# A change to a kernel

A Trainium2 kernel in Tile for eight cores. Each change is traced through the code before it is run; then its result is given, and at the end why.

## The inputs

From the reference program:

~~~python
kernel_name = 'mk_audio_tower_d1_tok_audfeat2048_r4_898000'
~~~

The reference program's inputs, by name, type and shape, before any split over the cores:

~~~text
x: bfloat16 [64, 750, 1]
L0_tok_W: bfloat16 [512, 128]
L0_tok_b: bfloat16 [512]
L0_attn_Wq: bfloat16 [512, 2048]
L0_attn_bq: bfloat16 [2048]
L0_attn_Wk: bfloat16 [512, 2048]
L0_attn_bk: bfloat16 [2048]
L0_attn_Wv: bfloat16 [512, 2048]
L0_attn_bv: bfloat16 [2048]
L0_attn_Wo: bfloat16 [2048, 512]
L0_attn_bo: bfloat16 [512]
L0_ffn_gate_w: bfloat16 [2816, 512]
L0_ffn_down_w: bfloat16 [512, 1408]
L0_ffn_gate_norm_w: bfloat16 [512]
L0_ffn_down_norm_w: bfloat16 [1408]
~~~

## The kernel

This version passes the check below.

~~~python
import concourse.bass as bass
from concourse import mybir
BF = mybir.dt.bfloat16
F16 = mybir.dt.float16
F32 = mybir.dt.float32
ALU = mybir.AluOpType
ACT = mybir.ActivationFunctionType
AX = mybir.AxisListType
AXES = ("core_a", "core_b", "hbm")
NB = 8
T = 10
D = 512
H = 16
INTER = 1408
GC = 352
DC = 64
NEG = -1.0e30
SCALE = 1.0 / (128.0 ** 0.5)
M16 = 1536.0
EPS = 1e-5
def input_shard_spec():
    return {
        "x": (AXES, None, None),
        "L0_attn_Wq": (None, AXES),
        "L0_attn_Wk": (None, AXES),
        "L0_attn_Wv": (None, AXES),
        "L0_attn_bv": (AXES,),
        "L0_attn_Wo": (AXES, None),
        "L0_ffn_gate_w": (AXES, None),
        "L0_ffn_down_w": (AXES, None),
    }
def kernel(tc, ins, outs):
    nc = tc.nc
    ET = mybir.EngineType
    with (
        tc.sbuf_pool(name="sb", bufs=1) as sb,
        tc.psum_pool(name="pf", bufs=1) as pf,
        tc.psum_pool(name="ps", bufs=4) as ps,
        tc.manual_schedule(engines={ET.PE, ET.Activation, ET.DVE, ET.Pool}),
    ):
        body(tc, nc, ins, outs, sb, pf, ps)
def body(tc, nc, ins, outs, sb, pf, ps):
    vec, act, pe, pool = nc.vector, nc.scalar, nc.tensor, nc.gpsimd
    out = outs[0].rearrange("b t d -> (b t) d")
    def bank(shape, dt=F32):
        return ps.tile(shape, dt, name="bank", tag="bank")
    def tile(shape, dt, name):
        return sb.tile(shape, dt, name=name)
    def row(name):
        return ins[name].rearrange("(o n) -> o n", o=1)
    def mm(o, lhsT, rhs, start, stop=True):
        pe.matmul(o, lhsT, rhs, start=start, stop=stop, skip_group_check=True)
    x8 = tile([NB, 750], BF, "x8")
    W = tile([128, 4, 129], BF, "W")
    brow = tile([1, 512], BF, "brow")
    wq = tile([128, 4, 256], BF, "wq")
    wk = tile([128, 4, 256], BF, "wk")
    gw = tile([88, 4, 512], BF, "gw")
    dw = tile([64, INTER], BF, "dw")
    wv = tile([128, 4, 256], BF, "wv")
    wo = tile([128, 2, 512], BF, "wo")
    cbq = tile([2, 8, 256], BF, "cbq")
    cbk = tile([2, 8, 256], BF, "cbk")
    cv4 = tile([128, 2, 4], BF, "cv4")
    nc.vector.memset(cv4[:], 0.0)
    borow = tile([1, 512], BF, "borow")
    g1 = tile([96, 512], BF, "g1")
    g2r = tile([1, INTER], BF, "g2r")
    ld = nc.sync.dma_start
    ld(out=W[:, :, 0:128], in_=ins["L0_tok_W"].rearrange("(c d) p -> d c p", d=128))
    ld(out=W[:, :, 128:129], in_=ins["L0_tok_b"].rearrange("(c d o) -> d c o", d=128, o=1))
    ld(out=x8[:], in_=ins["x"].rearrange("b s o -> b (s o)"))
    ld(out=wq[:], in_=ins["L0_attn_Wq"].rearrange("(c d) n -> d c n", d=128))
    ld(out=brow[:], in_=row("L0_tok_b"))
    ld(out=gw[:], in_=ins["L0_ffn_gate_w"].rearrange("(r p) k -> p r k", p=88))
    ld(out=wk[:], in_=ins["L0_attn_Wk"].rearrange("(c d) n -> d c n", d=128))
    ld(out=wv[:], in_=ins["L0_attn_Wv"].rearrange("(c d) n -> d c n", d=128))
    ld(out=wo[:], in_=ins["L0_attn_Wo"].rearrange("(h d) n -> d h n", d=128))
    ld(out=cbq[1:2], in_=ins["L0_attn_bq"].rearrange("(o r n) -> o r n", o=1, r=8))
    ld(out=cbk[1:2], in_=ins["L0_attn_bk"].rearrange("(o r n) -> o r n", o=1, r=8))
    ld(out=cv4[:].rearrange("p h j -> p (h j)")[:, 1:8:6], in_=ins["L0_attn_bv"].rearrange("(h d) -> d h", d=128))
    ld(out=borow[:], in_=row("L0_attn_bo"))
    ld(out=g2r[:], in_=row("L0_ffn_down_norm_w"))
    act.preload_act_table(ACT.Exp)
    fillsrc = tile([128, 512], BF, "fillsrc")
    vec.memset(fillsrc[:], 0.0)
    mean_w = tile([128, 128], BF, "mean_w")
    vec.memset(mean_w[:], 1.0 / 512.0)
    ones = tile([1, 128], BF, "ones")
    vec.memset(ones[:], 1.0)
    ones32 = tile([128, 128], F32, "ones32")
    vec.memset(ones32[:], 1.0)
    wsum = tile([128, 3], F32, "wsum")
    vec.memset(wsum[:], 0.0)
    PT96 = tile([128, 3, 32], BF, "PT96")
    vec.memset(PT96[:], 0.0)
    PT80 = tile([128, 96], BF, "PT80")
    vec.memset(PT80[:], 0.0)
    st2 = tile([96, 2], F32, "st2")
    vec.memset(st2[:], 1.0)
    m16 = tile([128, 1], F32, "m16")
    vec.memset(m16[:], M16)
    nm16 = tile([128, 1], F32, "nm16")
    vec.memset(nm16[:], -M16)
    UT = [tile([128, 4, 96], BF, "UT%d" % i) for i in range(4)]
    for u in UT:
        vec.memset(u[:, :, 90:96], 0.0)
    wT = tile([32, 96], BF, "wT")
    vec.memset(wT[:, 90:96], 0.0)
    irep = tile([96, 32], F32, "irep")
    Pblk = tile([96, 3, 128], BF, "Pblk")
    vec.memset(Pblk[:], 0.0)
    ident = tile([128, 128], BF, "ident")
    pool.memset(ident[:], 1.0)
    pool.affine_select(out=ident[:], in_=ident[:], pattern=[[-1, 128]], compare_op=ALU.is_equal,
                       fill=0.0, base=0, channel_multiplier=1)
    dTp = pf.tile([128, 11, DC], BF, name="dTp")
    L = [pf.tile([96, 8, 32], F32, name="L%d" % i) for i in range(2)]
    h2 = pf.tile([96, 512], F32, name="h2")
    def warm(b, n):
        b = b[:] if len(b.shape) == 2 else b[:].rearrange("p h t -> p (h t)")
        for _ in range(n):
            mm(b, mean_w[:, 0:96], fillsrc[:, 0:b.shape[1]], True)
    Mq = tile([128, 256], BF, "Mq")
    Mk = tile([128, 256], BF, "Mk")
    cqrow = tile([1, 256], BF, "cqrow")
    ckrow = tile([1, 256], BF, "ckrow")
    Mqall = tile([128, 8, 256], BF, "Mqall")
    Mkall = tile([128, 8, 256], BF, "Mkall")
    wsgall = tile([128, 8, 2], F32, "wsgall")
    wsdall = tile([128, 8, 1], F32, "wsdall")
    Mvo = [tile([128, 512], BF, "Mvo%d" % i) for i in range(2)]
    Mvoall = [tile([128, 8, 512], BF, "Mvoall%d" % i) for i in range(2)]
    E4 = tile([4, 512], BF, "E4")
    Eall = tile([32, 512], BF, "Eall")
    gT = [tile([128, 4, 176], BF, "gT%d" % i) for i in range(2)]
    gall = [tile([128, 8, 4, 176], BF, "gall%d" % i) for i in range(2)]
    dT = tile([128, 11, DC], BF, "dT")
    dall = tile([128, 8, 11, DC], BF, "dall")
    fin = [tile([80, 256], BF, "fin%d" % i) for i in range(2)]
    finall = [tile([80, 8, 256], BF, "finall%d" % i) for i in range(2)]
    shared = [Mqall[:], Mkall[:], cbq[0:1], cbk[0:1], wsgall[:], wsdall[:], Mvoall[0][:], Mvoall[1][:], Eall[:],
              gall[0][:], gall[1][:], dall[:], finall[0][:], finall[1][:]]
    with tc.collective(replica_groups=[list(range(8))], shared_outs=shared, sems=len(shared)) as cc:
        used = []
        def gather(dst, src, pat="R p f -> S p R f"):
            i = len(used)
            used.append(i)
            inc = cc.remote_dma_broadcast_einops(dst, src, remote_sem=cc.sems[i], repeat=pat)
            return lambda: cc.wait_inc(cc.sems[i], inc, acquire=[dst])
        phalf = tile([128, 1], F32, "phalf")
        pool.memset(phalf[:], 0.5)
        mhalf = tile([128, 1], F32, "mhalf")
        pool.memset(mhalf[:], -0.5)
        mone = tile([128, 1], F32, "mone")
        pool.memset(mone[:], -1.0)
        w32 = tile([96, 8, 2, 2], BF, "w32")
        pool.memset(w32[:], 1.0)
        ident16 = tile([128, 128], F16, "ident16")
        pool.tensor_copy(ident16[:], ident[:])
        repl = tile([32, 3, 32], BF, "repl")
        pool.tensor_copy(repl[:], ident[0:32, 0:32].unsqueeze(1).to_broadcast([32, 3, 32]))
        mask0 = tile([32, 32], BF, "mask0")
        pool.memset(mask0[:], NEG)
        for k in range(T):
            pool.affine_select(out=mask0[:], in_=mask0[:], pattern=[[-1, 32]], compare_op=ALU.not_equal,
                               fill=0.0, base=-3 * k, channel_multiplier=1)
        maskh = tile([32, 8, 32], BF, "maskh")
        pool.tensor_copy(maskh[:], mask0[:].unsqueeze(1).to_broadcast([32, 8, 32]))
        bones = tile([96, 3, 32], BF, "bones")
        pool.memset(bones[:], 1.0)
        pool.affine_select(out=bones[:], in_=bones[:], pattern=[[-32, 3], [0, 32]], compare_op=ALU.is_ge,
                           fill=0.0, base=0, channel_multiplier=1)
        pool.affine_select(out=bones[:], in_=bones[:], pattern=[[32, 3], [0, 32]], compare_op=ALU.is_ge,
                           fill=0.0, base=31, channel_multiplier=-1)
        warm(h2, 5)
        mps = bank([128, 129])
        for c in range(4):
            mm(mps[:], mean_w[:], W[:, c, :], c == 0, c == 3)
        Wc = tile([128, 4, 129], BF, "Wc")
        vec.tensor_tensor(out=Wc[:], in0=W[:], in1=mps[:].unsqueeze(1).to_broadcast([128, 4, 129]), op=ALU.subtract)
        wtp = bank([128, 4, 128], BF)
        for c in range(4):
            pe.transpose(wtp[:, c, :], W[:, c, 0:128], ident[:])
        WT = tile([128, 512], BF, "WT")
        act.copy(WT[:], wtp[:].rearrange("p c d -> p (c d)"))
        xt = bank([128, T, NB], BF)
        for n in range(T):
            pe.transpose(xt[:, n, :], x8[:, 64 * n:64 * n + 128], ident[0:NB, 0:NB])
        vec.tensor_copy(PT96[:, 0:2, 0:30].rearrange("p g (n b) -> p g n b", b=3),
                        xt[:, :, 0:6].rearrange("p n (g b) -> p g n b", g=2))
        vec.tensor_copy(PT96[:, 2, 0:30].rearrange("p (n b) -> p n b", b=3)[:, :, 0:2], xt[:, :, 6:8])
        act.copy(PT80[:, 0:80].rearrange("p (b n) -> p n b", b=NB), xt[:])
        warm(h2, 1)
        vec.tensor_reduce(out=irep[:], in_=ident[0:96, 0:96].rearrange("p (g j) -> p j g", g=3), axis=AX.X, op=ALU.add)
        mq = bank([128, 256])
        for c in range(4):
            mm(mq[:], Wc[:, c, 0:128], wq[:, c, :], c == 0, c == 3)
        vec.tensor_copy(Mq[:], mq[:])
        wait_Mq = gather(Mqall[:], Mq[:])
        mm(h2[:], PT96[:].rearrange("p g t -> p (g t)"), WT[:], True, False)
        mm(h2[:], ones[:, 0:96], brow[:], False)
        gabs = tile([88, 2, 512], BF, "gabs")
        act.activation(out=gabs[:], in_=gw[:, 0:2, :], func=ACT.Abs, accum_out=wsum[0:88, 0:1])
        cqp = bank([1, 256])
        for c in range(4):
            mm(cqp[:], Wc[:, c, 128:129], wq[:, c, :], c == 0)
        act.copy(cqrow[:], cqp[:])
        wait_cq = gather(cbq[0:1], cqrow[:])
        act.activation(out=gabs[:], in_=gw[:, 2:4, :], func=ACT.Abs, accum_out=wsum[0:88, 1:2])
        st = tile([96, 6], F32, "st")
        vec.bn_stats(out=st[:], in_=h2[:])
        mv1 = tile([96, 2], F32, "mv1")
        vec.bn_aggr(out=mv1[:], in_=st[:])
        vec.tensor_scalar(out=mv1[:, 1:2], in0=mv1[:, 1:2], scalar1=EPS, scalar2=None, op0=ALU.add)
        pool.tensor_tensor(out=st2[:, 0:1], in0=mv1[:, 1:2], in1=mhalf[0:96, :], op=ALU.pow)
        rstd = st2[:, 0:1]
        mk = bank([128, 256])
        for c in range(4):
            mm(mk[:], Wc[:, c, 0:128], wk[:, c, :], c == 0, c == 3)
        vec.tensor_copy(Mk[:], mk[:])
        wait_wsg = gather(wsgall[:], wsum[:, 0:2])
        wait_Mk = gather(Mkall[:], Mk[:])
        pool.memset(dw[:, 0:1], 0.0)
        ld(out=dw[:], in_=ins["L0_ffn_down_w"][:, :])
        ld(out=g1[:], in_=row("L0_ffn_gate_norm_w").to_broadcast([96, 512]))
        ptok = bank([96, 128], BF)
        pe.transpose(ptok[:], PT96[:].rearrange("p g t -> p (g t)"), ident[:])
        ckp = bank([1, 256])
        for c in range(4):
            mm(ckp[:], Wc[:, c, 128:129], wk[:, c, :], c == 0)
        act.copy(ckrow[:], ckp[:])
        wait_ck = gather(cbk[0:1], ckrow[:])
        Pn = tile([96, 128], BF, "Pn")
        vec.tensor_scalar(out=Pn[:], in0=ptok[:], scalar1=rstd, scalar2=None, op0=ALU.mult)
        st2b = tile([96, 2], BF, "st2b")
        vec.tensor_copy(st2b[:], st2[:])
        mvT = tile([128, 2, 128], BF, "mvT")
        def mv_mm(h):
            mv = bank([128, 129])
            for c in range(4):
                mm(mv[:], wv[:, c, 128 * h:128 * h + 128], Wc[:, c, :], c == 0, c == 3)
            act.copy(mvT[:, h, :], mv[:, 0:128])
            act.copy(cv4[:, h, 2 * h:2 * h + 1], mv[:, 128:129])
        mv_mm(0)
        pnp = bank([128, 96], BF)
        pe.transpose(pnp[:], Pn[:], ident[0:96, 0:96])
        PnT = tile([128, 90], BF, "PnT")
        vec.tensor_copy(PnT[:].rearrange("p (g t) -> p g t", g=3), pnp[:].rearrange("p (g t) -> p g t", g=3)[:, :, 0:30])
        r2p = bank([2, 96], BF)
        pe.transpose(r2p[:], st2b[:], ident[0:96, 0:96])
        R2 = tile([2, 90], BF, "R2")
        vec.tensor_copy(R2[:].rearrange("p (g t) -> p g t", g=3), r2p[:].rearrange("p (g t) -> p g t", g=3)[:, :, 0:30])
        mv_mm(1)
        wait_Mvo = []
        for h in range(2):
            mo = bank([128, 512])
            mm(mo[:], mvT[:, h, :], wo[:, h, :], True)
            act.copy(Mvo[h][:], mo[:])
            wait_Mvo.append(gather(Mvoall[h][:], Mvo[h][:]))
        dg = tile([96, 32], BF, "dg")
        vec.tensor_scalar(out=dg[:], in0=irep[:], scalar1=rstd, scalar2=None, op0=ALU.mult)
        for g in range(3):
            vec.tensor_copy(Pblk[32 * g:32 * g + 32, g, :], Pn[32 * g:32 * g + 32, :])
        def mean_abs(wait, allt, n, name):
            wait()
            sp = bank([128, allt.shape[1] * allt.shape[2]])
            pe.matmul(sp[:], ones32[:], allt[:].rearrange("p r j -> p (r j)"), start=True, stop=True)
            junk = tile([128, allt.shape[1] * allt.shape[2]], F32, name + "j")
            m = tile([128, 1], F32, name + "m")
            act.activation(out=junk[:], in_=sp[:], func=ACT.Identity, scale=1.0 / n, accum_out=m[:])
            inv = tile([128, 1], F32, name + "i")
            pool.tensor_scalar(out=m[:], in0=m[:], scalar1=EPS, scalar2=None, op0=ALU.max)
            pool.tensor_tensor(out=inv[:], in0=m[:], in1=mone[:], op=ALU.pow)
            return m, inv
        wmg, wig = mean_abs(wait_wsg, wsgall, 2.0 * INTER * D, "g")
        gq = tile([88, 4, 512], F16, "gq")
        for j in range(2):
            pool.tensor_scalar(out=gq[:, 2 * j:2 * j + 2, :], in0=gw[:, 2 * j:2 * j + 2, :], scalar1=wig[0:88, :], scalar2=M16,
                               op0=ALU.mult, op1=ALU.add)
        for i in range(2):
            mm(L[i][:], repl[:].rearrange("p g j -> p (g j)"), maskh[:], True, False)
        warm(h2, 2)
        wait_Mq()
        Q = tile([128, 3, 160, 3], BF, "Q")
        K = tile([128, 2, 8, 90], BF, "K")
        Qv = Q[:].rearrange("p g (n k) b -> p k (g n) b", k=16)
        qb = [bank([128, 4, 90]) for _ in range(4)]
        for blk in range(16):
            mm(qb[blk // 4][:, blk % 4, :], Mqall[:, blk // 2, 128 * (blk % 2):128 * (blk % 2) + 128], PnT[:], blk % 4 == 0, False)
        wait_cq()
        for blk in range(16):
            o = 128 * (blk % 2)
            mm(qb[blk // 4][:, blk % 4, :], cbq[:, blk // 2, o:o + 128], R2[:], False)
        for b4 in range(4):
            src = qb[b4][:].rearrange("p k (m b) -> p k m b", b=3)
            (vec.tensor_copy, act.copy)[b4 % 2](Qv[:, 4 * b4:4 * b4 + 4], src)
        wait_Mk()
        kb = [bank([128, 4, 90]) for _ in range(4)]
        for part in range(2):
            if part == 1:
                wait_ck()
            for b4 in range(4):
                i = b4 // 2
                for k in range(4):
                    r = 4 * (b4 % 2) + k
                    if part == 0:
                        mm(kb[b4][:, k, :], Mkall[:, r, 128 * i:128 * i + 128], PnT[:], k == 0, False)
                    else:
                        mm(kb[b4][:, k, :], cbk[:, r, 128 * i:128 * i + 128], R2[:], False)
        for b4 in range(4):
            e = (vec.tensor_copy, act.copy, act.copy, act.copy)[b4]
            e(K[:, b4 // 2, 4 * (b4 % 2):4 * (b4 % 2) + 4, :], kb[b4][:])
        for i in range(2):
            for r in range(8):
                h = 2 * r + i
                for g in range(3):
                    mm(L[i][32 * g:32 * g + 30, r, 0:30], Q[:, g, h * T:h * T + T, :].rearrange("p t b -> p (t b)"),
                       K[:, i, r, 30 * g:30 * g + 30], False)
        mx = tile([96, 2, 8], F32, "mx")
        Ds = [tile([96, 4, 32], F32, "Ds%d" % i) for i in range(4)]
        Ex = [tile([96, 4, 32], BF, "Ex%d" % i) for i in range(4)]
        sm = tile([96, 2, 8], F32, "sm")
        A = [tile([96, 4, 32], BF, "A%d" % i) for i in range(4)]
        AT = [tile([96, 4, 32], BF, "AT%d" % i) for i in range(4)]
        wtmp = tile([96, 2, 8, 32], F32, "wtmp")
        wred = tile([96, 2, 8], F32, "wred")
        rbc = tile([96, 32], BF, "rbc")
        ub = [None] * 4
        wait_g = [None, None]
        vt, ac = vec.tensor_copy, act.copy
        def sl(ch):
            return ch // 2, slice(4 * (ch % 2), 4 * (ch % 2) + 4)
        def s_exp(ch):
            i, s = sl(ch)
            vec.tensor_reduce(out=mx[:, i, s], in_=L[i][:, s, :], axis=AX.X, op=ALU.max)
            vec.tensor_tensor(out=Ds[ch][:], in0=L[i][:, s, :], in1=mx[:, i, s].unsqueeze(2).to_broadcast([96, 4, 32]), op=ALU.subtract)
            act.activation(out=Ex[ch][:], in_=Ds[ch][:], func=ACT.Exp, scale=SCALE)
        def s_norm(ch):
            i, s = sl(ch)
            vec.tensor_reduce(out=sm[:, i, s], in_=Ex[ch][:], axis=AX.X, op=ALU.add)
            vec.reciprocal(out=sm[:, i, s], in_=sm[:, i, s])
            (pool if ch < 3 else vec).tensor_tensor(out=A[ch][:], in0=Ex[ch][:], op=ALU.mult,
                                                    in1=sm[:, i, s].unsqueeze(2).to_broadcast([96, 4, 32]))
        def s_t(ch):
            vec.transpose(out=AT[ch][:].rearrange("p h t -> p (h t)"), in_=A[ch][:].rearrange("p h t -> p (h t)"))
        def s_w(ch):
            i, s = sl(ch)
            pool.tensor_tensor(out=wtmp[:, i, s], in0=A[ch][:], in1=rbc[:].unsqueeze(1).to_broadcast([96, 4, 32]), op=ALU.mult)
        def u_mm(ch):
            ub[ch] = bank([128, 3, 4, 30])
            for g in range(3):
                mm(ub[ch][:, g], Pblk[:, g, :], AT[ch][:, :, 0:30].rearrange("p h (n b) -> p h b n", b=3), g == 0)
        def u_ev(ch, parts):
            lo = 0
            for e, n in parts:
                e(UT[ch][:, lo:lo + n, 0:90].rearrange("p h (g j) -> p h g j", g=3),
                  ub[ch][:, :, lo:lo + n, :].rearrange("p g h j -> p h g j"))
                lo += n
        def o_mm(ch):
            i, s = sl(ch)
            for k in range(4):
                mm(h2[:], UT[ch][:, k, :], Mvoall[i][:, s.start + k, :], False, False)
        def gate_t(j):
            tp = bank([128, 4, 2, 88], F16)
            for kc in range(4):
                for r in range(2):
                    pe.transpose(tp[:, kc, r, :], gq[:, 2 * j + r, kc * 128:kc * 128 + 128], ident16[0:88, 0:88])
            act.activation(out=gT[j][:], in_=tp[:].rearrange("p a r n -> p a (r n)"), func=ACT.Sign, bias=nm16[:])
            wait_g[j] = gather(gall[j][:], gT[j][:], "R p c f -> S p R c f")
        e4 = bank([4, 512])
        for h in range(2):
            mm(e4[:], cv4[:, h, :], wo[:, h, :], h == 0, h == 1)
        act.copy(E4[:], e4[:])
        wait_E = gather(Eall[:], E4[:], "R p f -> S (R p) f")
        rbp = bank([96, 32])
        mm(rbp[:], bones[:].rearrange("p g j -> p (g j)"), dg[:], True)
        act.copy(rbc[:], rbp[:])
        for kc in range(11):
            pe.transpose(dTp[:, kc, :], dw[:, kc * 128:kc * 128 + 128], ident[0:64, 0:64])
        s_exp(0)
        s_exp(1)
        s_norm(0)
        gate_t(0)
        s_exp(2)
        s_t(0)
        u_mm(0)
        u_ev(0, [(vt, 2), (ac, 2)])
        warm(h2, 2)
        mm(h2[:], PT80[:], WT[:], True, False)
        mm(h2[:], ones[:, 0:96], brow[:], False, False)
        mm(h2[:], ones[:, 0:96], borow[:], False, False)
        s_norm(1)
        s_exp(3)
        wait_Mvo[0]()
        o_mm(0)
        s_t(1)
        u_mm(1)
        u_ev(1, [(ac, 4)])
        s_norm(2)
        o_mm(1)
        gate_t(1)
        s_t(2)
        u_mm(2)
        u_ev(2, [(ac, 4)])
        s_norm(3)
        s_t(3)
        s_w(0)
        s_w(1)
        u_mm(3)
        wait_Mvo[1]()
        o_mm(2)
        u_ev(3, [(vt, 2), (ac, 2)])
        s_w(2)
        s_w(3)
        o_mm(3)
        dabs = tile([128, 11, DC], BF, "dabs")
        act.activation(out=dabs[:], in_=dTp[:], func=ACT.Abs, accum_out=wsum[:, 2:3])
        wait_wsd = gather(wsdall[:], wsum[:, 2:3])
        for i in range(2):
            vec.tensor_reduce(out=wred[:, i], in_=wtmp[:, i], axis=AX.X, op=ALU.add)
            vec.tensor_copy(w32[:, :, i, 0], wred[:, i, :])
        wtp2 = bank([32, 96], BF)
        pe.transpose(wtp2[:], w32[:].rearrange("p r i j -> p (r i j)"), ident[0:96, 0:96])
        vec.tensor_copy(wT[:, 0:90].rearrange("p (g b n) -> p g b n", g=3, b=3),
                        wtp2[:].rearrange("p (g t) -> p g t", g=3)[:, :, 0:30].rearrange("p g (n b) -> p g b n", b=3))
        wait_E()
        mm(h2[:], wT[:], Eall[:], False)
        st3 = tile([96, 6], F32, "st3")
        vec.bn_stats(out=st3[:], in_=h2[:])
        m2 = tile([96, 2], F32, "m2")
        vec.bn_aggr(out=m2[:], in_=st3[:])
        h2s = tile([96, 512], F32, "h2s")
        act.copy(h2s[:], h2[:])
        y1 = tile([96, 512], F32, "y1")
        vec.scalar_tensor_tensor(out=y1[:], in0=h2[:], scalar=m2[:, 0:1], in1=g1[:], op0=ALU.subtract, op1=ALU.mult)
        q1 = tile([96, 1], F32, "q1")
        pool.tensor_scalar(out=q1[:], in0=m2[:, 1:2], scalar1=1.0 + EPS, scalar2=EPS * EPS, op0=ALU.mult, op1=ALU.add)
        pool.tensor_tensor(out=q1[:], in0=q1[:], in1=phalf[0:96, :], op=ALU.pow)
        q1s = tile([96, 1], F32, "q1s")
        pool.tensor_scalar(out=q1s[:], in0=q1[:], scalar1=EPS / 127.0, scalar2=0.0, op0=ALU.mult, op1=ALU.add)
        a1 = tile([96, 1], F32, "a1")
        vec.tensor_reduce(out=a1[:], in_=y1[:], axis=AX.X, op=ALU.max, apply_absolute_value=True)
        t1 = tile([96, 1], F32, "t1")
        vec.tensor_scalar(out=t1[:], in0=a1[:], scalar1=1.0 / 127.0, scalar2=q1s[:], op0=ALU.mult, op1=ALU.max)
        f1 = tile([96, 1], F32, "f1")
        vec.reciprocal(out=f1[:], in_=t1[:])
        xq = tile([96, 512], F16, "xq")
        xT = tile([128, 4, 96], BF, "xT")
        g2 = tile([96, INTER], BF, "g2")
        for k, (lo, hi) in enumerate(((0, 512), (512, 1024), (1024, INTER))):
            gp2 = bank([96, hi - lo])
            mm(gp2[:], ones[:, 0:96], g2r[:, lo:hi], True)
            act.copy(g2[:, lo:hi], gp2[:])
        wmd, wid = mean_abs(wait_wsd, wsdall, 1.0 * INTER * D, "d")
        dz = tile([128, 11, DC], F16, "dz")
        act.activation(out=dz[:], in_=dTp[:], func=ACT.Identity, scale=wid[:], bias=m16[:])
        act.activation(out=dT[:], in_=dz[:], func=ACT.Sign, bias=nm16[:])
        act.preload_act_table(ACT.Silu)
        wait_d = gather(dall[:], dT[:], "R p c f -> S p R c f")
        warm(L[0], 10)
        for j in range(2):
            vec.tensor_scalar(out=xq[:, 256 * j:256 * j + 256], in0=y1[:, 256 * j:256 * j + 256], scalar1=f1[:], scalar2=M16,
                              op0=ALU.mult, op1=ALU.add)
            xp = bank([128, 2, 96], F16)
            for c in range(2):
                pe.transpose(xp[:, c, :], xq[:, 256 * j + 128 * c:256 * j + 128 * c + 128], ident16[0:96, 0:96])
            if j == 0:
                act.activation(out=xT[:, 0:2, :], in_=xp[:], func=ACT.Identity, bias=nm16[:])
            else:
                vec.tensor_scalar(out=xT[:, 2:4, :], in0=xp[:], scalar1=-M16, scalar2=None, op0=ALU.add)
        ag = tile([96, 1], F32, "ag")
        rq1 = tile([96, 1], F32, "rq1")
        vec.reciprocal(out=rq1[:], in_=q1[:])
        vec.tensor_scalar(out=ag[:], in0=t1[:], scalar1=rq1[:], scalar2=wmg[0:96, :], op0=ALU.mult, op1=ALU.mult)
        hh = tile([96, 4, GC], BF, "hh")
        y2 = tile([96, 4, GC], BF, "y2")
        g2v = g2[:].rearrange("p (r n) -> p r n", r=4)
        amx = tile([96, 4], F32, "amx")
        ssq = tile([96, 4], F32, "ssq")
        sq = tile([96, GC], BF, "sq")
        vpre = tile([96, 1], F32, "vpre")
        eag = tile([96, 1], F32, "eag")
        vec.tensor_scalar(out=eag[:], in0=ag[:], scalar1=ag[:], scalar2=1.0 / (EPS * INTER), op0=ALU.mult, op1=ALU.mult)
        vec.reciprocal(out=eag[:], in_=eag[:])
        for st_ in range(4):
            j, rp = st_ // 2, st_ % 2
            if rp == 0:
                wait_g[j]()
            gp = bank([96, 2, 176])
            up = bank([96, 2, 176])
            for c in range(4):
                mm(gp[:], xT[:, c, :], gall[j][:, 2 * rp:2 * rp + 2, c, :], c == 0, c == 3)
            for c in range(4):
                mm(up[:], xT[:, c, :], gall[j][:, 4 + 2 * rp:6 + 2 * rp, c, :], c == 0, c == 3)
            sg = tile([96, 2, 176], F32, "sg%d" % st_)
            hs = hh[:, 2 * rp:2 * rp + 2, 176 * j:176 * j + 176]
            ys = y2[:, 2 * rp:2 * rp + 2, 176 * j:176 * j + 176]
            act.activation(out=sg[:], in_=gp[:], func=ACT.Silu, scale=ag[:])
            vec.tensor_tensor(out=hs, in0=sg[:], in1=up[:], op=ALU.mult)
            act.activation(out=sq[:].rearrange("p (a b) -> p a b", a=2), in_=hs, func=ACT.Square, accum_out=ssq[:, st_:st_ + 1])
            vec.tensor_tensor(out=ys, in0=hs, in1=g2v[:, 2 * rp:2 * rp + 2, 176 * j:176 * j + 176], op=ALU.mult)
            vec.tensor_reduce(out=amx[:, st_:st_ + 1], in_=ys, axis=AX.XY, op=ALU.max, apply_absolute_value=True)
            if st_ == 2:
                vec.tensor_scalar(out=vpre[:], in0=ssq[:, 0:1], scalar1=ssq[:, 1:2], scalar2=eag[:], op0=ALU.add, op1=ALU.add)
                vec.tensor_tensor(out=vpre[:], in0=vpre[:], in1=ssq[:, 2:3], op=ALU.add)
        pw = tile([96, 1], F32, "pw")
        pool.tensor_scalar(out=pw[:], in0=ssq[:, 3:4], scalar1=vpre[:], scalar2=None, op0=ALU.add)
        pool.tensor_tensor(out=pw[:], in0=pw[:], in1=phalf[0:96, :], op=ALU.pow)
        a2 = tile([96, 1], F32, "a2")
        vec.tensor_reduce(out=a2[:], in_=amx[:], axis=AX.X, op=ALU.max)
        vec.tensor_scalar(out=a2[:], in0=a2[:], scalar1=1.0 / 127.0, scalar2=None, op0=ALU.mult)
        t3 = tile([96, 1], F32, "t3")
        vec.tensor_scalar(out=t3[:], in0=pw[:], scalar1=EPS / (127.0 * INTER ** 0.5), scalar2=a2[:], op0=ALU.mult, op1=ALU.max)
        f2 = tile([96, 1], F32, "f2")
        vec.reciprocal(out=f2[:], in_=t3[:])
        hq = tile([96, INTER], F16, "hq")
        y2f = y2[:].rearrange("p r n -> p (r n)")
        hT = tile([128, 11, 96], BF, "hT")
        warm(L[0], 16)
        for k, (lo, hi) in enumerate(((0, 4), (4, 8), (8, 11))):
            vec.tensor_scalar(out=hq[:, 128 * lo:128 * hi], in0=y2f[:, 128 * lo:128 * hi], scalar1=f2[:], scalar2=M16,
                              op0=ALU.mult, op1=ALU.add)
            hp = bank([128, hi - lo, 96], F16)
            for c in range(lo, hi):
                pe.transpose(hp[:, c - lo, :], hq[:, 128 * c:128 * c + 128], ident16[0:96, 0:96])
            if k != 1:
                act.activation(out=hT[:, lo:hi, :], in_=hp[:], func=ACT.Identity, bias=nm16[:])
            else:
                vec.tensor_scalar(out=hT[:, lo:hi, :], in0=hp[:], scalar1=-M16, scalar2=None, op0=ALU.add)
        ad = tile([96, 1], F32, "ad")
        rpw = tile([96, 1], F32, "rpw")
        wmdc = tile([96, 1], F32, "wmdc")
        vec.tensor_scalar(out=wmdc[:], in0=wmd[0:96, :], scalar1=INTER ** 0.5, scalar2=None, op0=ALU.mult)
        vec.reciprocal(out=rpw[:], in_=pw[:])
        vec.tensor_scalar(out=ad[:], in0=t3[:], scalar1=rpw[:], scalar2=wmdc[:], op0=ALU.mult, op1=ALU.mult)
        wait_d()
        ov = out.rearrange("(r i) d -> i r d", r=8)
        waits = []
        for j in range(2):
            op = bank([96, 256])
            for c in range(11):
                mm(op[:], hT[:, c, :], dall[:, 4 * j:4 * j + 4, c, :], c == 0, c == 10)
            vec.scalar_tensor_tensor(out=fin[j][:], in0=op[0:80, :], scalar=ad[0:80, :], in1=h2s[0:80, 256 * j:256 * j + 256],
                                     op0=ALU.mult, op1=ALU.add)
            waits.append(gather(finall[j][:], fin[j][:]))
        for j in range(2):
            waits[j]()
            (nc.sync, nc.scalar)[j].dma_start(out=ov[:, :, 256 * j:256 * j + 256], in_=finall[j][:])
~~~

## The check

Each version is built for the chip and then run in the instruction-level simulator with its race detector on. The run must end, and the outputs must be finite and agree with the reference within bounds. A version can fail by a data race, a semaphore race, a deadlock, NaN or inf, wrong values, a read of memory that it has not written, or a refusal by the build. The simulator fills memory that was never written with NaN and refuses most reads of bytes that still belong to an earlier tile. Tile gives a tile its slot at its first write; tiles of one tag take their slots in the order in which the code first writes them, while other ready work may be reordered; a deadlock over slots is found when the kernel is built.

## Change 1, to the kernel above

~~~diff
--- before.py
+++ after.py
@@ -224,6 +224,15 @@
         pool.memset(dw[:, 0:1], 0.0)
         ld(out=dw[:], in_=ins["L0_ffn_down_w"][:, :])
         ld(out=g1[:], in_=row("L0_ffn_gate_norm_w").to_broadcast([96, 512]))
+        mvT = tile([128, 2, 128], BF, "mvT")
+        def mv_mm(h):
+            mv = bank([128, 129])
+            for c in range(4):
+                mm(mv[:], wv[:, c, 128 * h:128 * h + 128], Wc[:, c, :], c == 0, c == 3)
+            act.copy(mvT[:, h, :], mv[:, 0:128])
+            act.copy(cv4[:, h, 2 * h:2 * h + 1], mv[:, 128:129])
+        mv_mm(0)
+        mv_mm(1)
         ptok = bank([96, 128], BF)
         pe.transpose(ptok[:], PT96[:].rearrange("p g t -> p (g t)"), ident[:])
         ckp = bank([1, 256])
@@ -235,14 +244,6 @@
         vec.tensor_scalar(out=Pn[:], in0=ptok[:], scalar1=rstd, scalar2=None, op0=ALU.mult)
         st2b = tile([96, 2], BF, "st2b")
         vec.tensor_copy(st2b[:], st2[:])
-        mvT = tile([128, 2, 128], BF, "mvT")
-        def mv_mm(h):
-            mv = bank([128, 129])
-            for c in range(4):
-                mm(mv[:], wv[:, c, 128 * h:128 * h + 128], Wc[:, c, :], c == 0, c == 3)
-            act.copy(mvT[:, h, :], mv[:, 0:128])
-            act.copy(cv4[:, h, 2 * h:2 * h + 1], mv[:, 128:129])
-        mv_mm(0)
         pnp = bank([128, 96], BF)
         pe.transpose(pnp[:], Pn[:], ident[0:96, 0:96])
         PnT = tile([128, 90], BF, "PnT")
@@ -251,7 +252,6 @@
         pe.transpose(r2p[:], st2b[:], ident[0:96, 0:96])
         R2 = tile([2, 90], BF, "R2")
         vec.tensor_copy(R2[:].rearrange("p (g t) -> p g t", g=3), r2p[:].rearrange("p (g t) -> p g t", g=3)[:, :, 0:30])
-        mv_mm(1)
         wait_Mvo = []
         for h in range(2):
             mo = bank([128, 512])
@@ -273,6 +273,13 @@
             pool.tensor_scalar(out=m[:], in0=m[:], scalar1=EPS, scalar2=None, op0=ALU.max)
             pool.tensor_tensor(out=inv[:], in0=m[:], in1=mone[:], op=ALU.pow)
             return m, inv
+        wait_Mq()
+        Q = tile([128, 3, 160, 3], BF, "Q")
+        K = tile([128, 2, 8, 90], BF, "K")
+        Qv = Q[:].rearrange("p g (n k) b -> p k (g n) b", k=16)
+        qb = [bank([128, 4, 90]) for _ in range(4)]
+        for blk in range(16):
+            mm(qb[blk // 4][:, blk % 4, :], Mqall[:, blk // 2, 128 * (blk % 2):128 * (blk % 2) + 128], PnT[:], blk % 4 == 0, False)
         wmg, wig = mean_abs(wait_wsg, wsgall, 2.0 * INTER * D, "g")
         gq = tile([88, 4, 512], F16, "gq")
         for j in range(2):
@@ -280,14 +287,6 @@
                                op0=ALU.mult, op1=ALU.add)
         for i in range(2):
             mm(L[i][:], repl[:].rearrange("p g j -> p (g j)"), maskh[:], True, False)
-        warm(h2, 2)
-        wait_Mq()
-        Q = tile([128, 3, 160, 3], BF, "Q")
-        K = tile([128, 2, 8, 90], BF, "K")
-        Qv = Q[:].rearrange("p g (n k) b -> p k (g n) b", k=16)
-        qb = [bank([128, 4, 90]) for _ in range(4)]
-        for blk in range(16):
-            mm(qb[blk // 4][:, blk % 4, :], Mqall[:, blk // 2, 128 * (blk % 2):128 * (blk % 2) + 128], PnT[:], blk % 4 == 0, False)
         wait_cq()
         for blk in range(16):
             o = 128 * (blk % 2)
@@ -368,55 +367,51 @@
                     pe.transpose(tp[:, kc, r, :], gq[:, 2 * j + r, kc * 128:kc * 128 + 128], ident16[0:88, 0:88])
             act.activation(out=gT[j][:], in_=tp[:].rearrange("p a r n -> p a (r n)"), func=ACT.Sign, bias=nm16[:])
             wait_g[j] = gather(gall[j][:], gT[j][:], "R p c f -> S p R c f")
+        rbp = bank([96, 32])
+        mm(rbp[:], bones[:].rearrange("p g j -> p (g j)"), dg[:], True)
+        act.copy(rbc[:], rbp[:])
+        s_exp(0)
+        s_exp(1)
+        s_norm(0)
+        s_exp(2)
+        s_t(0)
+        warm(h2, 2)
+        u_mm(0)
+        u_ev(0, [(ac, 4)])
+        s_norm(1)
+        s_exp(3)
+        s_t(1)
+        warm(h2, 1)
+        mm(h2[:], PT80[:], WT[:], True, False)
+        mm(h2[:], ones[:, 0:96], brow[:], False, False)
+        mm(h2[:], ones[:, 0:96], borow[:], False, False)
+        u_mm(1)
+        u_ev(1, [(ac, 4)])
+        wait_Mvo[0]()
+        o_mm(0)
         e4 = bank([4, 512])
         for h in range(2):
             mm(e4[:], cv4[:, h, :], wo[:, h, :], h == 0, h == 1)
         act.copy(E4[:], e4[:])
         wait_E = gather(Eall[:], E4[:], "R p f -> S (R p) f")
-        rbp = bank([96, 32])
-        mm(rbp[:], bones[:].rearrange("p g j -> p (g j)"), dg[:], True)
-        act.copy(rbc[:], rbp[:])
-        for kc in range(11):
-            pe.transpose(dTp[:, kc, :], dw[:, kc * 128:kc * 128 + 128], ident[0:64, 0:64])
-        s_exp(0)
-        s_exp(1)
-        s_norm(0)
-        gate_t(0)
-        s_exp(2)
-        s_t(0)
-        u_mm(0)
-        u_ev(0, [(vt, 2), (ac, 2)])
-        warm(h2, 2)
-        mm(h2[:], PT80[:], WT[:], True, False)
-        mm(h2[:], ones[:, 0:96], brow[:], False, False)
-        mm(h2[:], ones[:, 0:96], borow[:], False, False)
-        s_norm(1)
-        s_exp(3)
-        wait_Mvo[0]()
-        o_mm(0)
-        s_t(1)
-        u_mm(1)
-        u_ev(1, [(ac, 4)])
         s_norm(2)
-        o_mm(1)
-        gate_t(1)
         s_t(2)
+        s_w(0)
+        s_w(1)
         u_mm(2)
         u_ev(2, [(ac, 4)])
         s_norm(3)
         s_t(3)
-        s_w(0)
-        s_w(1)
+        o_mm(1)
         u_mm(3)
-        wait_Mvo[1]()
-        o_mm(2)
         u_ev(3, [(vt, 2), (ac, 2)])
         s_w(2)
         s_w(3)
-        o_mm(3)
-        dabs = tile([128, 11, DC], BF, "dabs")
-        act.activation(out=dabs[:], in_=dTp[:], func=ACT.Abs, accum_out=wsum[:, 2:3])
-        wait_wsd = gather(wsdall[:], wsum[:, 2:3])
+        gate_t(0)
+        wait_Mvo[1]()
+        o_mm(2)
+        for kc in range(11):
+            pe.transpose(dTp[:, kc, :], dw[:, kc * 128:kc * 128 + 128], ident[0:64, 0:64])
         for i in range(2):
             vec.tensor_reduce(out=wred[:, i], in_=wtmp[:, i], axis=AX.X, op=ALU.add)
             vec.tensor_copy(w32[:, :, i, 0], wred[:, i, :])
@@ -424,12 +419,18 @@
         pe.transpose(wtp2[:], w32[:].rearrange("p r i j -> p (r i j)"), ident[0:96, 0:96])
         vec.tensor_copy(wT[:, 0:90].rearrange("p (g b n) -> p g b n", g=3, b=3),
                         wtp2[:].rearrange("p (g t) -> p g t", g=3)[:, :, 0:30].rearrange("p g (n b) -> p g b n", b=3))
+        o_mm(3)
+        gate_t(1)
         wait_E()
         mm(h2[:], wT[:], Eall[:], False)
         st3 = tile([96, 6], F32, "st3")
         vec.bn_stats(out=st3[:], in_=h2[:])
         m2 = tile([96, 2], F32, "m2")
         vec.bn_aggr(out=m2[:], in_=st3[:])
+        act.preload_act_table(ACT.Silu)
+        dabs = tile([128, 11, DC], BF, "dabs")
+        act.activation(out=dabs[:], in_=dTp[:], func=ACT.Abs, accum_out=wsum[:, 2:3])
+        wait_wsd = gather(wsdall[:], wsum[:, 2:3])
         h2s = tile([96, 512], F32, "h2s")
         act.copy(h2s[:], h2[:])
         y1 = tile([96, 512], F32, "y1")
@@ -452,12 +453,6 @@
             gp2 = bank([96, hi - lo])
             mm(gp2[:], ones[:, 0:96], g2r[:, lo:hi], True)
             act.copy(g2[:, lo:hi], gp2[:])
-        wmd, wid = mean_abs(wait_wsd, wsdall, 1.0 * INTER * D, "d")
-        dz = tile([128, 11, DC], F16, "dz")
-        act.activation(out=dz[:], in_=dTp[:], func=ACT.Identity, scale=wid[:], bias=m16[:])
-        act.activation(out=dT[:], in_=dz[:], func=ACT.Sign, bias=nm16[:])
-        act.preload_act_table(ACT.Silu)
-        wait_d = gather(dall[:], dT[:], "R p c f -> S p R c f")
         warm(L[0], 10)
         for j in range(2):
             vec.tensor_scalar(out=xq[:, 256 * j:256 * j + 256], in0=y1[:, 256 * j:256 * j + 256], scalar1=f1[:], scalar2=M16,
@@ -469,6 +464,11 @@
                 act.activation(out=xT[:, 0:2, :], in_=xp[:], func=ACT.Identity, bias=nm16[:])
             else:
                 vec.tensor_scalar(out=xT[:, 2:4, :], in0=xp[:], scalar1=-M16, scalar2=None, op0=ALU.add)
+        wmd, wid = mean_abs(wait_wsd, wsdall, 1.0 * INTER * D, "d")
+        dz = tile([128, 11, DC], F16, "dz")
+        act.activation(out=dz[:], in_=dTp[:], func=ACT.Identity, scale=wid[:], bias=m16[:])
+        act.activation(out=dT[:], in_=dz[:], func=ACT.Sign, bias=nm16[:])
+        wait_d = gather(dall[:], dT[:], "R p c f -> S p R c f")
         ag = tile([96, 1], F32, "ag")
         rq1 = tile([96, 1], F32, "rq1")
         vec.reciprocal(out=rq1[:], in_=q1[:])
~~~

### Trace

1. Hunks in order.
 - (a) `mvT`, `mv_mm` and both calls move ahead of `ptok`: tag "bank", `mvT`, `cv4`.
 - (b, c) The old definition and the old calls go.
 - (d) `wait_Mq()`, `Q`, `K`, `qb` and the 16 `Mqall` matmuls move ahead of `mean_abs(wait_wsg, ...)`.
 - (e) Their old place goes, along with `warm(h2, 2)`.
 - (f) The attention section is reordered: `rbp` first, `e4` and its gather after `o_mm(0)`, `gate_t(0)` and the `dTp` transposes late.
 - (g) `o_mm(3)` and `gate_t(1)` follow `wtp2`; the Silu preload, `dabs` and the `wsd` gather follow `bn_aggr`.
 - (h, i) `mean_abs(wait_wsd, ...)`, `dz`, `dT` and `wait_d` move after the `xT` loop.

2. PSUM space. `dTp` is 11*64*2 = 1408 bytes, one bank. Each `L` is 8*32*4 = 1024 bytes, padded to one bank, so two. `h2` is 2048 bytes, one. `ps` has `bufs=4`, so four. The total is 8, the full PSUM which the Trainium skill gives per partition (PSUM — Partial Sum Buffer). No fifth "bank" slot exists.

3. Hunk (a). Does `mv_mm` read anything not yet written? It reads `wv` (loaded at the top) and `Wc` (written before `mq`). Its two `mv` banks are read by `act.copy` into `mvT` and `cv4` directly after each group. Each is released by ACT work that needs no later PE instruction. The `cv4` columns, 2h = 0 and 2, are in distinct h planes, as before. Closed.

4. Hunk (d), slots. `qb = [bank([128, 4, 90]) for _ in range(4)]`; each tile is 4*90*4 = 1440 bytes. Trip blk=0 first writes qb[0], blk=4 qb[1], blk=8 qb[2], blk=12 qb[3], each with start True. Earlier tiles such as `mo` drain through `act.copy(Mvo[h][:], mo[:])`, so those four writes obtain slots. After blk=15 all four slots hold `qb`.

5. What follows on PE? `mean_abs` runs `sp = bank([128, allt.shape[1] * allt.shape[2]])`, here [128,16], then `pe.matmul(sp[:], ones32[:], ...)`. That is a fifth tile of the tag at its first write. Which `qb` tile can be released by then? The readers are `(vec.tensor_copy, act.copy)[b4 % 2](Qv[...], src)`, and they stand after `mm(qb[blk // 4][:, blk % 4, :], cbq[...], R2[:], False)`. Those 16 `cbq` matmuls are PE instructions later than the `sp` matmul.

6. Can the `cbq` matmuls go first? `tc.manual_schedule(engines={ET.PE, ET.Activation, ET.DVE, ET.Pool})` names PE, so its written order is what stands. Then `sp` waits for a slot, qb[0] is released only after its evacuation on DVE, and that evacuation waits for cbq blk 0 to 3, which queue behind `sp` on PE. The cycle is closed: no `qb` tile is free earlier, since each of the four has later `cbq` accesses. In the earlier text `mean_abs` preceded `qb`, so `sp` was drained by `act.activation(out=junk[:], ...)` first. This is independent of timing and is found at build.

7. Would the ACT side loosen it? `act.activation(out=junk[:], in_=sp[:], ...)` precedes the ACT copies of qb[1] and qb[3], so these are also behind `sp`. That only adds a second edge to the cycle.

8. Hunk (f). Does a new order read early? `rbp` reads `dg` and `bones`, both written. `s_w(0)` reads `rbc`, filled just after `rbp`. `o_mm(0)` follows the `PT80` start matmul and `wait_Mvo[0]()`; `o_mm(2)` and `o_mm(3)` follow `wait_Mvo[1]()`. The trailing `warm` is before the `PT80` start, so the `h2` sum is not erased. The tag in u_mm(0..3), `e4`, `tp` and `wtp2` has evacuations right after each write. Closed.

9. Hunks (g) to (i). `dabs` reads `dTp` after the transposes; the `wsd` gather follows `accum_out=wsum[:, 2:3]`. The `sp` of the second `mean_abs` comes when the `xp` banks already have their readers. Gathers number 14 as before (`used` against `sems=len(shared)`), and each wait closes over its own index, so a changed order keeps each pair. The Silu preload ahead of Abs and Sign moves table loads; the Trainium skill says a load is normally placed before an activation that needs one (ScalarE: Activation LUTs). No value fault seen.

10. Ranking: steps 5 and 6 give the only fault, certain on the written PE order and met at build. The forecast is a deadlock over the four "bank" slots between `sp` and `qb`. The remaining doubt is whether PE work could be reordered despite the manual schedule.

Verdict before the run: it deadlocks (chance of passing: 6 in 100).

### Result

The version deadlocked.

~~~text
concourse.bass_interp.DeadlockException: Deadlock detected!
Tile bank_377 (needed by I-378, InstMatmult from kernel.py::268) is waiting for a slot of tag 'bank' (without tag= or offset=, a tile's tag is its name) of pool 'ps' (bufs=4); all of that tag's slots are held by bank_356, bank_357, bank_358, bank_359.
If the tiles on a line above must be live at the same time, raise bufs= for their tag or give some of them another tag.
Core 0, ins I-381, InstActivation from kernel.py::271 deadlocked waiting for instruction I-378, InstMatmult from kernel.py::268 to complete in instruction I-381
Core 0, ins I-383, InstTensorScalarPtr from kernel.py::273 deadlocked waiting for instruction I-381, InstActivation from kernel.py::271 to complete in instruction I-383
Core 0, ins I-384, InstTensorTensor from kernel.py::274 deadlocked waiting for instruction I-383, InstTensorScalarPtr from kernel.py::273 to complete in instruction I-384
Core 0, ins I-386, InstTensorScalarPtr from kernel.py::286 deadlocked waiting for instruction I-384, InstTensorTensor from kernel.py::274 to complete in instruction I-386
Core 0, ins I-387, InstTensorScalarPtr from kernel.py::286 deadlocked waiting for instruction I-384, InstTensorTensor from kernel.py::274 to complete in instruction I-387
Core 0, ins I-387, InstTensorScalarPtr from kernel.py::286 deadlocked waiting for instruction I-386, InstTensorScalarPtr from kernel.py::286 to start in instruction I-387
Core 0, ins I-388, InstMatmult from kernel.py::52 deadlocked waiting for instruction I-378, InstMatmult from kernel.py::268 to start in instruction I-388
Core 0, ins I-389, InstMatmult from kernel.py::52 deadlocked waiting for instruction I-388, InstMatmult from kernel.py::52 to start in instruction I-389
Core 0, ins I-390, InstRemoteWaitInc from kernel.py::150 deadlocked waiting for instruction I-387, InstTensorScalarPtr from kernel.py::286 to start in instruction I-390
Core 0, ins I-391, InstMatmult from kernel.py::52 deadlocked
~~~

## Trying a fix

Steps 5 and 6 found it: `bank_377` is `sp`, first written by I-378 at line 268; `bank_356` to `bank_359` are the four `qb` tiles. A repair must place `mean_abs` after the `qb` evacuations; this keeps the `Mqall` matmuls early, as the change wants.

~~~diff
--- before.py
+++ after.py
@@ -281,9 +281,4 @@
         for blk in range(16):
             mm(qb[blk // 4][:, blk % 4, :], Mqall[:, blk // 2, 128 * (blk % 2):128 * (blk % 2) + 128], PnT[:], blk % 4 == 0, False)
-        wmg, wig = mean_abs(wait_wsg, wsgall, 2.0 * INTER * D, "g")
-        gq = tile([88, 4, 512], F16, "gq")
-        for j in range(2):
-            pool.tensor_scalar(out=gq[:, 2 * j:2 * j + 2, :], in0=gw[:, 2 * j:2 * j + 2, :], scalar1=wig[0:88, :], scalar2=M16,
-                               op0=ALU.mult, op1=ALU.add)
         for i in range(2):
             mm(L[i][:], repl[:].rearrange("p g j -> p (g j)"), maskh[:], True, False)
@@ -295,4 +290,9 @@
             src = qb[b4][:].rearrange("p k (m b) -> p k m b", b=3)
             (vec.tensor_copy, act.copy)[b4 % 2](Qv[:, 4 * b4:4 * b4 + 4], src)
+        wmg, wig = mean_abs(wait_wsg, wsgall, 2.0 * INTER * D, "g")
+        gq = tile([88, 4, 512], F16, "gq")
+        for j in range(2):
+            pool.tensor_scalar(out=gq[:, 2 * j:2 * j + 2, :], in0=gw[:, 2 * j:2 * j + 2, :], scalar1=wig[0:88, :], scalar2=M16,
+                               op0=ALU.mult, op1=ALU.add)
         wait_Mk()
         kb = [bank([128, 4, 90]) for _ in range(4)]
~~~

The `cbq` matmuls and four evacuations now precede `sp`, so a slot frees without it. The fourth `kb` tile then needs a slot back from `qb` or `sp`; the `junk` activation releases `sp` and waits for no `kb` matmul. `gq` is still written before `gate_t(0)`. No byte of space is added. The remaining risk is a fault in the reordered later hunks that the deadlock hid; a recount of their banks shows none. Chance of passing: 88 in 100.

The patched version passed the check.

The run confirms that a slot for `sp` frees once the `cbq` matmuls and the `qb` evacuations precede it, and that the reordered later hunks pass with it; none was tested alone, and nothing was run on a chip. The patch cures the fault for the check. It gives up the place of `mean_abs` and `gq` between the `Mqall` and `cbq` matmuls. The word "must" in the try is too strong: with `mean_abs` ahead of the first writes of `qb`, as in the kernel before the change, this cycle does not arise either.

## Why change 1 failed

The deciding rule comes from the message and the code: a tile's first write waits for a free slot of its tag, and on an engine in `tc.manual_schedule` everything written later waits behind it.

In the kernel before the change, `mean_abs` stood before `qb`. Its `sp` was drained by its own `act.activation`, and no slot that it needed depended on a PE instruction behind it.

On a chip. The build stops while the instructions are being ordered, so no program exists and nothing reaches a chip.

The trace in hindsight. The forecast of a deadlock was right. Steps 4 to 6 decided it, and their recounts hold, as do the eight banks of step 2 and the 14 gathers of step 9.

The doubt in step 10, whether PE work could be reordered, is settled by I-388 waiting for I-378 to start. Step 7's ACT edge is supported in part: I-381 waits on I-378, but the ACT copies of `qb` are not in the printed lines of the message. Steps 8 and 9 closed hunks (f) to (i) by reading, which the failed run did not test. The patched version keeps those hunks unchanged and passes the check.

To carry over. When live tiles fill every slot of a tag and an engine in `tc.manual_schedule` comes to another first write of that tag, check that some slot can be released by work that does not stand or wait behind that write.
